# A change to a kernel

A Trainium2 kernel in Tile. Each change is traced through the code before it is run; then its result is given, and at the end why.

## The inputs

From the reference program:

~~~python
kernel_name = 'mk_perceiver_d1_seqx_r2_65d88d'
~~~

The reference program's inputs, by name, type and shape:

~~~text
x: float32 [1, 512, 512]
ctx_1024: float32 [1, 8192, 512]
L0_xattn_Wq: float32 [512, 1024]
L0_xattn_bq: float32 [1024]
L0_xattn_Wk: float32 [512, 1024]
L0_xattn_bk: float32 [1024]
L0_xattn_Wv: float32 [512, 1024]
L0_xattn_bv: float32 [1024]
L0_xattn_Wo: float32 [1024, 512]
L0_xattn_bo: float32 [512]
L0_attn_norm1_w: float32 [512]
L0_attn_norm2_w: float32 [512]
L0_attn_in_proj_w: float32 [2048, 512]
L0_attn_conv_w: float32 [1024, 1, 4]
L0_attn_conv_b: float32 [1024]
L0_attn_x_proj_w: float32 [64, 1024]
L0_attn_dt_proj_w: float32 [1024, 32]
L0_attn_dt_proj_b: float32 [1024]
L0_attn_A_log: float32 [1024, 16]
L0_attn_D: float32 [1024]
L0_attn_out_proj_w: float32 [512, 1024]
L0_attn_w1: float32 [2048, 512]
L0_attn_w3: float32 [2048, 512]
L0_attn_w2: float32 [512, 2048]
L0_ffn_router_w: float32 [16, 512]
L0_ffn_gate_up_w: float32 [16, 512, 1024]
L0_ffn_down_w: float32 [16, 512, 512]
L0_ffn_shared_gate_w: float32 [1024, 512]
L0_ffn_shared_up_w: float32 [1024, 512]
L0_ffn_shared_down_w: float32 [512, 1024]
~~~

## The kernel

This version passes the check below. Parts that the changes do not touch are left out, as marked.

~~~python
from contextlib import ExitStack
import concourse.bass as bass
import concourse.tile as tile
from concourse import mybir
from concourse.masks import make_identity
from concourse._compat import with_exitstack
F16 = mybir.dt.float16
F32 = mybir.dt.float32
AF = mybir.ActivationFunctionType
ALU = mybir.AluOpType
AX = mybir.AxisListType
PSUM = bass.MemoryType.PSUM
DRAM = bass.MemoryType.DRAM
P = 128
NQ = 512
DM = 512
NC4 = DM // P
NPAIR = 8
CH = 512
NCH = 8192 // CH
NT = CH // P
WS = 16.0
WF = 64.0
PSHIFT = 6.93
NOV, MOV = 7, 2
VW = 130
NPASS = NPAIR // 2
NDC = NCH // 2
HQ = NQ // 2
NSTEP = 32
PASSN = 16 * (4 * 2592 + 8 * 406) + 2 * 2592 + 600
LAST = 8000
@with_exitstack
def perceiver_layer(ctx: ExitStack, tc: tile.TileContext, a: dict, out: bass.AP):
    nc = tc.nc
    const = ctx.enter_context(tc.tile_pool(name="const", bufs=1))
    scr = ctx.enter_context(tc.tile_pool(name="scr", bufs=1, space=DRAM))
    ident = const.tile([P, P], F32, name="ident")
    make_identity(nc, ident)
    x_sb = const.tile([P, 4, DM], F32, name="x_sb")
    oT = const.tile([P, 2, NPAIR, NQ], F16, name="oT", tag="big16")
    oTh, oTl = oT[:, 0], oT[:, 1]
    ctx_d = [scr.tile([P, 2, 2, 2, CH], F16, name=f"ctx_d{c}") for c in range(NCH)]
    v_d = [
        [scr.tile([P, 2 * NT, 4, VW], F16, name=f"v_d{g}_{c}") for c in range(NDC)]
        for g in range(NPASS)
    ]
    k_d = [[scr.tile([P, 2, 2 * CH], F16, name=f"k_d{p}_{c}") for c in range(NDC)] for p in range(NPAIR)]
    mlp_d = {
        n: [scr.tile([P, 2, 1024], F16, name=f"{n}_d{i}") for i in range(k)]
        for n, k in (("inp", 8), ("outp", 4), ("w1", 8), ("w3", 8), ("w2", 8), ("rsg", 4), ("rsu", 4), ("rsd", 4), ("Wo", 4))
    }
    y_d = scr.tile([(16 + NOV) * P, DM], F32, name="y_d")
    xd_d = scr.tile([(16 + NOV) * P, 2 * DM], F16, name="xd_d")
    def norm_stats(pool, src, tag):
        st = pool.tile([P, 4, 6], F32, name=f"st_{tag}", tag="st")
        mv = pool.tile([P, 4, 2], F32, name=f"mv_{tag}", tag="mv")
        for i in range(4):
            nc.vector.bn_stats(st[:, i, :], src[:, i, :])
            nc.vector.bn_aggr(mv[:, i, :], st[:, i, :])
        return mv
    def layernorm(pool, dst, src, tag, eps=1e-5):
        mv = norm_stats(pool, src, tag)
        rs = pool.tile([P, 4], F32, name=f"rs_{tag}", tag="rs")
        nc.vector.tensor_scalar(rs, mv[:, :, 1], eps, None, ALU.add)
        nc.scalar.activation(rs, rs, AF.Sqrt)
        nc.vector.reciprocal(rs, rs)
        for i in range(4):
            nc.vector.tensor_scalar(
                dst[:, i, :], src[:, i, :], mv[:, i, 0:1], rs[:, i : i + 1], ALU.subtract, ALU.mult
            )
    def rmsnorm(pool, dst, src, tag, eps=1e-6):
        mv = norm_stats(pool, src, tag)
        ms = pool.tile([P, 4], F32, name=f"ms_{tag}", tag="ms")
        nc.vector.tensor_mul(ms, mv[:, :, 0], mv[:, :, 0])
        nc.vector.tensor_add(ms, ms, mv[:, :, 1])
        nc.vector.tensor_scalar(ms, ms, eps, None, ALU.add)
        nc.scalar.activation(ms, ms, AF.Sqrt)
        nc.vector.reciprocal(ms, ms)
        for i in range(4):
            nc.vector.tensor_scalar(dst[:, i, :], src[:, i, :], ms[:, i : i + 1], None, ALU.mult)
    def transpose_split(src, hi, lo, scale=None, full=None):
        for d in range(NC4):
            pt = bank_j([P, NQ], F32, "pt_x")
            for i in range(4):
                nc.tensor.transpose(pt[:, i * P : (i + 1) * P], src[:, i, d * P : (d + 1) * P], ident)
            if scale is None:
                nc.scalar.copy(hi[:, d, :], pt)
                nc.vector.tensor_tensor(lo[:, d, :], pt, hi[:, d, :], ALU.subtract)
                if full is not None:
                    nc.scalar.copy(full[:, d, :], pt)
            else:
                sc = scale[:, d : d + 1]
                nc.scalar.activation(hi[:, d, :], pt, AF.Copy, scale=sc)
                nc.vector.scalar_tensor_tensor(lo[:, d, :], pt, sc, hi[:, d, :], ALU.mult, ALU.subtract)
    def split_dve(hi, lo, src):
        nc.vector.tensor_copy(hi, src)
        nc.vector.tensor_tensor(lo, src, hi, ALU.subtract)
    nc.scalar.preload_act_table_set("natural_log_exp_and_others")
    late, attn = ExitStack(), ExitStack()
    def R(es, name, bufs):
        return es.enter_context(tc.tile_pool(name=name, bufs=bufs, side="right", reuse_waits="tile"))
    ps_s = ctx.enter_context(tc.tile_pool(name="ps_s", bufs=2, space=PSUM))
    ps_o = ctx.enter_context(tc.tile_pool(name="ps_o", bufs=1, space=PSUM))
    ps_x = ctx.enter_context(tc.tile_pool(name="ps_x", bufs=2, space=PSUM))
    ps_j = ctx.enter_context(tc.tile_pool(name="ps_j", bufs=2, space=PSUM))
    jn = [0, True]
    def bank_j(shape, dtype, name):
        if jn[1]:
            jn[0] += 1
            if jn[0] % 3 == 0:
                return ps_o.tile(shape, dtype, name=name, tag="po1")
        return ps_j.tile(shape, dtype, name=name, tag="pj")
    L = R(late, "late", 1)
    sb1 = R(attn, "a1", 1)
    sb2 = R(attn, "a2", 2)
    sb3 = R(attn, "a3", 3)
    NB = 2
    btiles = []
    for i in range(NB):
        b = L.tile([P, 2, 2 * CH], F16, name=f"kb{i}")
        nc.gpsimd.memset(b[64:128], 0.0)
        nc.gpsimd.memset(b[64:65], WS * 8.0)
        btiles.append(b)
    NQT = 4
    qlms = []
    qhhs = [(L if i == (NPAIR - 1) % NQT else sb1).tile([P, 2, NQ], F16, name=f"qhh{i}") for i in range(NQT)]
    for i in range(NQT):
        t = (L if i == (NPAIR - 1) % NQT else sb1).tile([P, 2, NQ], F16, name=f"qlm{i}")
        nc.gpsimd.memset(t[64:128], 0.0)
        qlms.append(t)
    vss = [sb1.tile([P, 2, 4, VW], F16, name=f"vs{i}") for i in range(3)]
    for t in vss:
        nc.gpsimd.memset(t[:, :, :, 64:65], 0.0)
        nc.gpsimd.memset(t[:, :, :, 129:130], WS)
    bq_sb = sb1.tile([P, NPAIR], F32, name="bq_sb")
    bk_sb = sb1.tile([P, NPAIR], F32, name="bk_sb")
    bv_sb = L.tile([P, NPAIR], F32, name="bv_sb")
    def stage_w(src, n, tag, stage=("wst", 1), bufs=2):
        pool = L if stage[0] in ("k", "v") else sb2
        st = pool.tile([P, NC4, n], F32, name=f"wst_{tag}", tag=stage[0], bufs=stage[1])
        nc.sync.dma_start(st, src)
        return lambda: split_w(st, n, tag, bufs)
    def split_w(st, n, tag, bufs):
        hi = sb2.tile([P, NC4, n], F16, name=f"wh_{tag}", tag=f"wh{tag}", bufs=bufs)
        lo = sb2.tile([P, NC4, n], F16, name=f"wl_{tag}", tag=f"wl{tag}", bufs=bufs)
        nc.scalar.activation(hi, st, AF.Copy, scale=WS)
        nc.vector.scalar_tensor_tensor(lo, st, WS, hi, ALU.mult, ALU.subtract)
        return hi, lo
    def load_w(*x, **k):
        return stage_w(*x, **k)()
    xTh = sb1.tile([P, NC4, NQ], F16, name="xTh")
    xTl = sb1.tile([P, NC4, NQ], F16, name="xTl")
    def first_norm():
        xn = sb2.tile([P, 4, DM], F32, name="xn", tag="runm0", bufs=1)
        layernorm(sb1, xn, x_sb, "ln0")
        transpose_split(xn, xTh, xTl)
        bo_bc = sb2.tile([P, DM], F32, name="bo_bc", tag="t2k", bufs=4)
        nc.sync.dma_start(bo_bc, a["bo"].to_broadcast((P, DM)))
        for i in range(4):
            nc.gpsimd.tensor_tensor(x_sb[:, i, :], x_sb[:, i, :], bo_bc, ALU.add)
    def mm3(ps, wh, wl, xh, xl, n, start=True, stop=True):
        for i in range(n):
            nc.tensor.matmul(ps, lhsT=wh(i), rhs=xh(i), start=start and i == 0, stop=False)
            nc.tensor.matmul(ps, lhsT=wh(i), rhs=xl(i), start=False, stop=False)
            nc.tensor.matmul(ps, lhsT=wl(i), rhs=xh(i), start=False, stop=stop and i == n - 1)
    state = [dict() for _ in range(NPAIR)]
    def qproj(p, w):
        wh, wl = w
        ps = bank_j([P, NQ], F32, f"psq{p}")
        mm3(ps, lambda i: wh[:, i, :], lambda i: wl[:, i, :], lambda i: xTh[:, i, :], lambda i: xTl[:, i, :], NC4)
        q32 = sb2.tile([P, NQ], F32, name="q32", tag="t2k", bufs=4)
        nc.scalar.activation(q32, ps, AF.Identity, bias=bq_sb[:, p : p + 1], scale=1.0 / WS)
        qh = sb2.tile([P, NQ], F16, name="qh", bufs=4)
        ql = sb2.tile([P, NQ], F16, name="ql", bufs=2)
        split_dve(qh, ql, q32)
        return qh, ql
    def qplace(p, qh, ql):
        qhh = qhhs[p % NQT]
        qlm = qlms[p % NQT]
        for hh in range(2):
            s = slice(hh * 64, hh * 64 + 64)
            nc.sync.dma_start(qhh[0:64, hh, :], qh[s])
            nc.sync.dma_start(qhh[64:128, hh, :], qh[s])
            nc.sync.dma_start(qlm[0:64, hh, :], ql[s])
        state[p]["q"] = qhh, qlm
    def ctx_first(c):
        t = []
        for j in (0, 2):
            u = sb3.tile([P, 2, 2, CH], F16, name="ctxc", tag="phl" if c % 2 else "ctxc", bufs=4)
            t.append(u)
            f = sb2.tile([P, 2, CH], F32, name="cf", tag="p32", bufs=3)
# ... lines 193 to 200 left out
    def ctx_load(c):
        t = []
        for j in range(2):
            u = sb3.tile([P, 2, 2, CH], F16, name="ctxc", tag="ctxc", bufs=4)
            nc.sync.dma_start(u, ctx_d[c][:, j])
            t.append(u)
        return t
    def kproj_units(p, c, ct, w, ks):
# ... lines 209 to 216 left out
        hl = sb3.tile([P, 2, CH], F16, name="khl", bufs=4)
# ... lines 218 to 244 left out
    def smax_units(c, i, qh, kh, runm, wide):
        if c == 0:
            runm[i] = sb2.tile([P, 4, 2, CH], F16, name=f"runm{i}", tag=f"runm{i}", bufs=1)
        for q2 in range(2):
            sf = sb3.tile([P, 2, 2, CH], F16, name="sf", bufs=2)
            pss = []
            for qi in range(2):
                qt = 2 * q2 + qi
                for hh in range(2):
                    s = slice(hh * 64, hh * 64 + 64)
                    pool, tag = (ps_s, "pss") if wide and qi else (ps_x, "px")
                    ps = pool.tile([P, CH], F32, name="psx", tag=tag)
# ... lines 257 to 271 left out
    def maxrow_units(p, i, runm):
        runm = runm[i]
        qlm = state[p]["q"][1]
        m = sb2.tile([P, 2, 4], F32, name="mx")
# ... lines 276 to 280 left out
        pt = bank_j([P, P], F32, "ptm")
        nc.tensor.transpose(pt[0:8, :], m.rearrange("p h q -> p (h q)"), ident)
        r = sb2.tile([8, P], F16, name="mrow")
# ... lines 284 to 291 left out
    def main_load(p, c):
        b = btiles[bcount[0] % NB]
        bcount[0] += 1
        kd = k_d[p][c].rearrange("(h d) x n -> d x h n", h=2)
        k = L.tile([P, 2, 2 * CH], F16, name="k", bufs=2)
        nc.sync.dma_start(k[0:64], kd[:, 0])
        nc.sync.dma_start(k[64:128], kd[:, 1])
        nc.sync.dma_start(b[0:64], kd[:, 0])
        v = L.tile([P, 2 * NT, 2, VW], F16, name="v", bufs=3)
        nc.sync.dma_start(v, v_d[p // 2][c][:, :, 2 * (p % 2) : 2 * (p % 2) + 2])
        return k, b, v
    def scores(u, m, ld, sp, alone=False):
# ... lines 304 to 308 left out
        for i in range(2):
# ... lines 310 to 312 left out
            ps = pool.tile([P, 2, HQ], F32, name="pss", tag=tag)
# ... lines 314 to 317 left out
        p32 = sp[0].tile([P, 2, 2, HQ], F32, name="p32", tag="p32", bufs=sp[2])
        phl = sp[1].tile([P, 2, 2, 2, HQ], F16, name="phl", tag="phl", bufs=4)
# ... lines 320 to 330 left out
    def av(po, m, x):
        v, ph, pl = x
        kw = dict(skip_group_check=True)
        for x in range(2):
            for i in range(2):
                t = (m % 4) * 2 + i
                for hh in range(2):
                    vv = v[:, t, hh]
                    for qt in range(2):
                        o, qs = po[hh][:, qt, :], slice(qt * P, (qt + 1) * P)
                        first = m == 0 and i == 0 and qt == 0
                        last = m == NSTEP - 1 and i == 1
# ... lines 343 to 347 left out
    def unit_end(u, po, sp):
        p, h = u
        oq = sp.tile([P, 2, 2, 64], F32, name="oq", tag="oq", bufs=1)
        rl = sp.tile([P, 2, 2], F32, name="rl", tag="rl", bufs=1)
        for hh in range(2):
            nc.scalar.copy(oq[:, :, hh, :], po[hh][:, :, 0:64])
        for hh in range(2):
            nc.vector.reciprocal(rl[:, hh], po[hh][:, :, VW - 1])
            nc.vector.tensor_tensor(oq[:, :, hh, :], po[hh][:, :, 65:129], oq[:, :, hh, :], ALU.add)
        for hh in range(2):
            nc.vector.tensor_tensor(
                oq[:, :, hh, :], oq[:, :, hh, :], rl[:, hh].unsqueeze(2).to_broadcast((P, 2, 64)), ALU.mult
            )
        yield
        pt = bank_j([P, 2, P], F32, "pto")
        for qt in range(2):
            nc.tensor.transpose(pt[:, qt, :], oq[:, qt].rearrange("q h d -> q (h d)"), ident)
        bv = bv_sb[:, p : p + 1]
        qs = slice(h * HQ, (h + 1) * HQ)
        ptf = pt.rearrange("d q n -> d (q n)")
        nc.scalar.activation(oTh[:, p, qs], ptf, AF.Identity, bias=bv)
        nc.vector.scalar_tensor_tensor(oTl[:, p, qs], ptf, bv, oTh[:, p, qs], ALU.add, ALU.subtract)
        yield
    passes = [0]
    def filler():
        side = []
        def pump():
            while side:
                u = next(side[0], None)
                if u is not None:
                    yield u
                    break
                side.pop(0)
        def pass_weights(g):
            pr = (2 * g, 2 * g + 1)
            out = []
            for src, n, tag, bufs in (
                (a["Wk"][pr[0]], P, "k", 4), (a["Wk"][pr[1]], P, "k", 4), (a["Wv"][g], 256, "v", 2),
                (a["Wq"][pr[0]], P, "q", 2), (a["Wq"][pr[1]], P, "q", 2),
            ):
                w = stage_w(src, n, tag, bufs=bufs)
                yield None
                out.append(w())
            yield out[0:2], out[2], out[3:5]
        nw = None
        for g in range(NPASS):
            pr = (2 * g, 2 * g + 1)
            if g == 0:
# ... lines 396 to 401 left out
                wk, wv = [wk0, wk1()], wv()
                nc.sync.dma_start(x_sb, a["x"])
                wq = [stage_w(a["Wq"][p], P, "q", ("v", 3)) for p in pr]
                nc.sync.dma_start(bq_sb, a["bq"])
# ... lines 406 to 453 left out
    def advance(ns):
        while done[0] < ns:
            u = next(fill, None)
            done[0] = 1e12 if u is None else done[0] + u
    PE = {mybir.EngineType.PE}
    ALL = PE | {mybir.EngineType.DVE, mybir.EngineType.Activation}
    def weight_prep():
        zero = sb2.tile([P, 2 * DM], F16, name="zero", tag="t2k", bufs=4)
        nc.gpsimd.memset(zero, 0.0)
        for k in range(16 + NOV):
            nc.sync.dma_start(xd_d[k * P : (k + 1) * P, :], zero)
            if k >= 16 + MOV:
                nc.sync.dma_start(y_d[k * P : (k + 1) * P, :], zero.bitcast(F32))
            if k % 4 == 3 or k == 15 + NOV:
                yield
        blocks = [(name, i, dst) for name in mlp_d for i, dst in enumerate(mlp_d[name])]
        def fetch(j):
            f = sb2.tile([P, 1024], F32, name="mpf", bufs=2)
            nc.sync.dma_start(f, a[blocks[j][0]][:, blocks[j][1]])
            return f
        nf = fetch(0)
        yield
        for j, (name, i, dst) in enumerate(blocks):
            f = nf
            if j + 1 < len(blocks):
                nf = fetch(j + 1)
            yield
            for h in range(2):
                sl = slice(h * 512, h * 512 + 512)
                hl = sb2.tile([P, 2, 512], F16, name="mph", tag="t2k", bufs=4)
                nc.vector.tensor_scalar(hl[:, 0], f[:, sl], WF, None, ALU.mult)
                nc.vector.scalar_tensor_tensor(hl[:, 1], f[:, sl], WF, hl[:, 0], ALU.mult, ALU.subtract)
                nc.sync.dma_start(dst[:, :, sl], hl)
                yield
# ... lines 488 to 490 left out
    NLAST = len(units) - 1
    LEAD = 27500
    loads = {}
    def load(j):
        if j < len(units) * NDC:
            loads[j] = main_load(units[j // NDC][0], j % NDC)
# ... lines 497 to 506 left out
    NFILL = 12 * NSTEP - 6
    rate = ((NPASS - 1) * PASSN + LAST - LEAD) / NFILL
    sp = (sb2, sb3, 3)
    po = []
    def drain():
        pu, pm, px = pend.pop(0)
        if pm == 0:
            po[:] = [ps_o.tile([P, 2, VW], F32, name=f"po{hh}", tag=f"po{hh}") for hh in range(2)]
        av(po, pm, px)
        if pm == NSTEP - 1:
            e = unit_end(pu, po, sp[0])
            next(e)
            enders.append(e)
    for n in range(NLAST * NSTEP):
# ... lines 521 to 527 left out
        if enders and m == 4:
            for _ in enders.pop(0):
                pass
        while len(pend) > (2 if m == 2 else 1):
# ... lines 532 to 539 left out
    while enders:
        for _ in enders.pop(0):
            pass
    attn.close()
# ... lines 544 to 547 left out
    u = units[NLAST]
    ready, tl = False, None
    for m in range(NSTEP):
        n = NLAST * NSTEP + m
        if m % 4 == 0:
            load(n // 4 + 1)
        cur = scores(u, m, loads[n // 4], sp, True)
        while len(pend) > 1:
            drain()
        pend.append((u, m, cur))
        if m == 0:
            tl = tail(tc, a, out, const, scr, ident, x_sb, mlp_d, oT, y_d, xd_d, (ps_s, ps_o, ps_x, bank_j))
        for _ in range(2):
            if m >= 1 and not ready:
                ready = next(tl)
    while pend:
        drain()
    for _ in enders.pop(0):
        pass
    jn[1] = True
    while not ready:
        ready = next(tl)
    late.close()
    for _ in tl:
        pass
def tail(tc, a, out, const, scr, ident, x_sb, mlp_d, oT, y_d, xd_d, psums):
    nc = tc.nc
    IW = 1.0 / WF
    H = 256
    I32 = mybir.dt.int32
    U32 = mybir.dt.uint32
    ps_s, ps_o, ps_x, bank_j = psums
    nacc = [0]
    oTh, oTl = oT[:, 0], oT[:, 1]
    es, M = ExitStack(), ExitStack()
    def pool(st, name, side):
        return st.enter_context(tc.tile_pool(name=name, bufs=1, side=side, reuse_waits="tile"))
    T, F = pool(es, "T", "left"), pool(es, "F", "left")
    m1, m2 = pool(M, "m1", "left"), pool(M, "m2", "left")
    def acc(i):
        if i < 2:
            return ps_s.tile([P, DM], F32, name=f"acc{i}", tag="pss")
        nacc[0] += 1
        if nacc[0] % 3 == 0:
            return ps_o.tile([P, DM], F32, name="acc3", tag="po0")
        return ps_x.tile([P, DM], F32, name="acc4", tag="px")
    def lnexp():
        tc.keep_in_program_order(nc.scalar.preload_act_table_set("natural_log_exp_and_others"))
    def rsqrt(out_, t, n, tag):
        nc.scalar.activation(out_, t, AF.Ln)
        nc.scalar.activation(out_, out_, AF.Exp, scale=-0.5)
        w = T.tile([P, n], F32, name=f"nw_{tag}", tag=f"nwt{n}", bufs=2)
        nc.vector.tensor_mul(w, out_, out_)
        nc.vector.tensor_mul(w, w, t)
        nc.vector.tensor_scalar(w, w, -0.5, 1.5, ALU.mult, ALU.add)
        nc.vector.tensor_mul(out_, out_, w)
    def stats(src, n, tag):
        st = T.tile([P, n, 6], F32, name=f"st_{tag}", tag=f"st{n}", bufs=2)
        mv = T.tile([P, n, 2], F32, name=f"mv_{tag}", tag=f"mv{n}", bufs=2)
        for i in range(n):
            nc.vector.bn_stats(st[:, i, :], src[:, i, :])
            nc.vector.bn_aggr(mv[:, i, :], st[:, i, :])
        return mv
    def small(n, name):
        return T.tile([P, n], F32, name=name, tag=f"sm{n}", bufs=6)
    def transposeT(src, hi, lo, scale=None):
        for dd in (0, 2):
            pt = bank_j([P, 2, H], F32, "pt")
            for d in range(2):
                for i in range(2):
                    nc.tensor.transpose(
                        pt[:, d, i * P : (i + 1) * P], src[:, i, (dd + d) * P : (dd + d + 1) * P], ident
                    )
            if scale is None:
                nc.scalar.copy(hi[:, dd : dd + 2, :], pt)
                nc.vector.tensor_tensor(lo[:, dd : dd + 2, :], pt, hi[:, dd : dd + 2, :], ALU.subtract)
            else:
                for d in range(2):
                    sc = scale[:, dd + d : dd + d + 1]
                    nc.scalar.activation(hi[:, dd + d, :], pt[:, d], AF.Copy, scale=sc)
                    nc.vector.scalar_tensor_tensor(
                        lo[:, dd + d, :], pt[:, d], sc, hi[:, dd + d, :], ALU.mult, ALU.subtract
                    )
    def mm_block(ps, w, j, xh, xl, first=True):
        wr = w.rearrange("p x (b d m) -> p x b d m", b=2, d=NC4)
        for i in range(NC4):
            nc.tensor.matmul(ps, lhsT=wr[:, 0, j, i, :], rhs=xh[:, i, :], start=i == 0, stop=False)
            nc.tensor.matmul(ps, lhsT=wr[:, 0, j, i, :], rhs=xl[:, i, :], start=False, stop=False)
            nc.tensor.matmul(ps, lhsT=wr[:, 1, j, i, :], rhs=xh[:, i, :], start=False, stop=i == NC4 - 1)
    def mm_down(ps, xh, xl, w, j, start, stop):
        wh, wl = w[:, 0, j * 512 : j * 512 + 512], w[:, 1, j * 512 : j * 512 + 512]
        nc.tensor.matmul(ps, lhsT=xh, rhs=wh, start=start, stop=False)
        nc.tensor.matmul(ps, lhsT=xh, rhs=wl, start=False, stop=False)
        nc.tensor.matmul(ps, lhsT=xl, rhs=wh, start=False, stop=stop)
    nw = T.tile([P, 2, NC4], F32, name="nw")
    nc.sync.dma_start(nw[:, 0], a["nw1"])
    nc.sync.dma_start(nw[:, 1], a["nw2"])
    cw = m1.tile([P, 8, 4], F32, name="cw")
    cb = m1.tile([P, 8], F32, name="cb")
    Dv = m1.tile([P, 8], F32, name="Dv")
    Av = m1.tile([P, 8, 16], F32, name="Av")
# ... lines 649 to 652 left out
    one = m1.tile([P, 1], F32, name="one")
    nc.gpsimd.memset(one, 1.0)
    xpf = m2.tile([P, 8, 64], F32, name="xpf", tag="w2k", bufs=5)
    nc.sync.dma_start(xpf, a["xp"])
    xpw = m1.tile([P, 2, 8, 64], F16, name="xpw")
    nc.scalar.activation(xpw[:, 0], xpf, AF.Copy, scale=WF)
    nc.vector.scalar_tensor_tensor(xpw[:, 1], xpf, WF, xpw[:, 0], ALU.mult, ALU.subtract)
    dtw = m1.tile([P, 1024], F16, name="dtw")
    dtx = m1.tile([P, 2, H], F16, name="dtx")
    nc.gpsimd.memset(dtw, 0.0)
    nc.gpsimd.memset(dtx, 0.0)
    nc.gpsimd.memset(dtx[96:98], 1.0)
    for h in range(2):
        sl = slice(h * 512, h * 512 + 512)
        dtf = m2.tile([32, 512], F32, name="dtf", tag="w2k", bufs=5)
        nc.sync.dma_start(dtf, a["dtw"][:, sl])
        nc.scalar.activation(dtw[0:32, sl], dtf, AF.Copy, scale=WF)
        nc.vector.scalar_tensor_tensor(dtw[64:96, sl], dtf, WF, dtw[0:32, sl], ALU.mult, ALU.subtract)
        dbf = m2.tile([1, 512], F32, name="dbf", tag="w2k", bufs=5)
        nc.sync.dma_start(dbf, a["dtb"][:, sl])
        dbh = m2.tile([1, 2, 512], F16, name="dbh", tag="w2k", bufs=5)
        nc.scalar.activation(dbh[:, 0], dbf, AF.Copy, scale=WF)
        nc.vector.scalar_tensor_tensor(dbh[:, 1], dbf, WF, dbh[:, 0], ALU.mult, ALU.subtract)
        nc.sync.dma_start(dtw[96:97, sl], dbh[:, 0])
        nc.sync.dma_start(dtw[97:98, sl], dbh[:, 1])
    nc.scalar.copy(dtw[32:64], dtw[0:32])
    u_sb = T.tile([P, 4, DM], F32, name="u_sb")
    xin = [m1.tile([P, 8, H], F32, name="xin0"), None]
    halo = m1.tile([P, 8, 3], F32, name="halo")
    nc.gpsimd.memset(halo, 0.0)
    carry = m1.tile([P, 8, 16], F32, name="carry")
    nc.gpsimd.memset(carry, 0.0)
    bc_d = [scr.tile([32, H], F32, name=f"bc_d{s}") for s in range(2)]
    def wload(n, i):
        w = F.tile([P, 2, 1024], F16, name="wpm", tag="wpm", bufs=5)
        nc.sync.dma_start(w, mlp_d[n][i])
        return w
    hT = [None, None]
    BC = [None, None]
    def prep(s):
        ts_ = slice(2 * s, 2 * s + 2)
        cols = slice(s * H, s * H + H)
        mv = stats(x_sb[:, ts_, :], 2, f"l1{s}")
        v1, r1, v2, r2 = (small(2, f"{n}{s}") for n in ("v1", "r1", "v2", "r2"))
        nc.vector.tensor_scalar(v1, mv[:, :, 1], 1e-5, None, ALU.add)
        rsqrt(r1, v1, 2, f"a{s}")
        nc.vector.tensor_mul(v2, r1, r1)
        nc.vector.tensor_mul(v2, v2, mv[:, :, 1])
        nc.vector.tensor_scalar(v2, v2, 1e-6, None, ALU.add)
        rsqrt(r2, v2, 2, f"b{s}")
        nc.vector.tensor_mul(r2, r2, r1)
        h = F.tile([P, 2, DM], F32, name="h", tag="h", bufs=1)
# ... lines 705 to 712 left out
        hp = m2.tile([P, 2, NC4, H], F16, name="hT", bufs=2)
# ... lines 714 to 716 left out
        xs = m2.tile([P, 2, 8, H], F16, name="xs")
        xcs = []
        def silu_split(s, i, src):
            for j in range(2):
                e = 2 * i + j
                nc.scalar.activation(xin[s][:, e], src[:, j], AF.Silu, bias=cb[:, e : e + 1])
                nc.scalar.activation(xs[:, 0, e, :], src[:, j], AF.Silu, bias=cb[:, e : e + 1])
            es_ = slice(2 * i, 2 * i + 2)
            nc.vector.tensor_tensor(xs[:, 1, es_, :], xin[s][:, es_], xs[:, 0, es_, :], ALU.subtract)
        for i in range(4):
# ... lines 727 to 730 left out
            xp = m2.tile([P, 2, H + 3], F32, name="xp", bufs=2)
# ... lines 732 to 735 left out
            if s:
                pc = bank_j([P, 2, H], F32, "pc")
                for j in range(2):
                    e = 2 * i + j
                    dg = m2.tile([P, 4, P], F32, name="dg", tag="w2k", bufs=5)
# ... lines 741 to 748 left out
            else:
                xc = m2.tile([P, 2, H], F32, name="xc", tag="w2k", bufs=5)
# ... lines 751 to 771 left out
        xd = m2.tile([64, H], F32, name="xd", tag="w2k", bufs=5)
        nc.scalar.activation(xd, psd, AF.Copy, scale=IW)
# ... lines 774 to 780 left out
    def load_bc(s, k, pool_):
        bf = bc_d[s].rearrange("(o n) t -> o (n t)", o=1)
        for nq in range(4):
            x = pool_.tile([P, 4, H], F32, name=f"bc{k}{nq}")
            o = (k * 16 + nq * 4) * H
            nc.sync.dma_start(x.rearrange("p n t -> p (n t)"), bf[:, o : o + 4 * H].to_broadcast((P, 4 * H)))
            BC[s][k, nq] = x
    dlu = {}
    def delta(s, q):
# ... lines 790 to 793 left out
        w2 = lambda n: m2.tile([P, 2, H], F32, name=n, tag="w2k", bufs=5)
        ex, u1, lg = w2("ex"), w2("u1"), w2("lgu")
        rl = w2("rl")
        nc.scalar.activation(ex, pd, AF.Abs, scale=IW)
        nc.scalar.activation(rl, pd, AF.Relu, scale=IW)
        nc.scalar.activation(ex, ex, AF.Exp, scale=-1.0)
# ... lines 800 to 803 left out
        dl = m2.tile([P, 2, H], F32, name="dl", bufs=2)
        nc.vector.tensor_add(dl, rl, lg)
        du = m2.tile([P, 2, H], F32, name="du", bufs=2)
# ... lines 807 to 811 left out
        zs = m2.tile([P, 2, H], F32, name="zs", bufs=2)
        nc.scalar.activation(zs, pz, AF.Silu, scale=IW)
# ... lines 814 to 816 left out
    def scan(s, b):
        q, j = b // 2, b % 2
        if j == 0:
            dlu[s, q].append(ps_s.tile([P, 2, H], F32, name="py", tag="pss"))
        dl, du, zs, py = dlu[s, q]
# ... lines 822 to 841 left out
    def gate(s, q, yT):
        dl, du, zs, py = dlu.pop((s, q))
        y = m2.tile([P, 2, H], F32, name="y", tag="w2k", bufs=5)
        nc.vector.tensor_mul(y, py, zs)
        nc.scalar.copy(yT[:, 0, 2 * q : 2 * q + 2, :], y)
        nc.vector.tensor_tensor(yT[:, 1, 2 * q : 2 * q + 2, :], y, yT[:, 0, 2 * q : 2 * q + 2, :], ALU.subtract)
    def outproj(s, yT, h2, fill=None):
# ... lines 849 to 862 left out
        h = F.tile([P, 2, DM], F32, name="h", tag="h", bufs=1)
# ... lines 864 to 869 left out
    def ffn(s, h2, names, pm):
        nf = len(mlp_d[names[0]])
        for f2 in range(nf):
            wg, wu, wd = (wload(n, f2) for n in names)
            pg = bank_j([P, 2, H], F32, "pg")
            pu = bank_j([P, 2, H], F32, "pu")
            for j in range(2):
                mm_block(pg[:, j, :], wg, j, h2[:, 0], h2[:, 1])
            for j in range(2):
                mm_block(pu[:, j, :], wu, j, h2[:, 0], h2[:, 1])
            g = F2.tile([P, 2, H], F32, name="g32", bufs=2)
            nc.scalar.activation(g, pg, AF.Silu, scale=IW)
            nc.vector.scalar_tensor_tensor(g, pu, IW, g, ALU.mult, ALU.mult)
            gg = F2.tile([P, 2, 2, H], F16, name="gg", bufs=2)
            nc.scalar.copy(gg[:, 0], g)
            nc.vector.tensor_tensor(gg[:, 1], g, gg[:, 0], ALU.subtract)
            yield
            for i in range(2):
                sl = slice(i * P, (i + 1) * P)
                for j in range(2):
                    k = 2 * f2 + j
                    mm_down(pm[i], gg[:, 0, j, sl], gg[:, 1, j, sl], wd, j, k == 0, k == 2 * nf - 1)
        for i in range(2):
            nc.vector.scalar_tensor_tensor(x_sb[:, 2 * s + i], pm[i], IW, x_sb[:, 2 * s + i], ALU.mult, ALU.add)
        yield
    rwf = T.tile([P, NC4, 16], F32, name="rwf")
    nc.sync.dma_start(rwf, a["rw"])
    rw = T.tile([P, 2, NC4, 16], F16, name="rw")
    nc.scalar.activation(rw[:, 0], rwf, AF.Copy, scale=WF)
    nc.vector.scalar_tensor_tensor(rw[:, 1], rwf, WF, rw[:, 0], ALU.mult, ALU.subtract)
    lg = T.tile([P, 4, 16], F32, name="lg")
    def ln2(s, xT, fill=lambda: None):
        ts_ = slice(2 * s, 2 * s + 2)
        mv = stats(x_sb[:, ts_, :], 2, f"l2{s}")
        v, r = small(2, f"lv{s}"), small(2, f"lr{s}")
        nc.vector.tensor_scalar(v, mv[:, :, 1], 1e-5, None, ALU.add)
        rsqrt(r, v, 2, f"d{s}")
        h = u_sb[:, ts_]
        for i in range(2):
            nc.vector.tensor_scalar(
                h[:, i], x_sb[:, 2 * s + i], mv[:, i, 0:1], r[:, i : i + 1], ALU.subtract, ALU.mult
            )
        fill()
        transposeT(h, xT[:, 0], xT[:, 1])
        fill()
        pl = bank_j([P, 2, 16], F32, "plg")
        for i in range(2):
            sl = slice(i * P, (i + 1) * P)
            n = 0
            for d in range(NC4):
                for x, y in ((0, 0), (0, 1), (1, 0)):
                    nc.tensor.matmul(
                        pl[:, i, :], lhsT=xT[:, x, d, sl], rhs=rw[:, y, d, :], start=n == 0, stop=n == 11
                    )
                    n += 1
        nc.scalar.activation(lg[:, ts_, :], pl, AF.Copy, scale=IW)
    MLP, RS = ("w1", "w3", "w2"), ("rsg", "rsu", "rsd")
    def h2tile():
        return F2.tile([P, 2, NC4, H], F16, name="h2", bufs=2)
    def wo_proj(s):
        w = [wload("Wo", i) for i in range(4)]
        for i in range(2 * s, 2 * s + 2):
            px = bank_j([P, DM], F32, "pwo")
            sl = slice(i * P, (i + 1) * P)
            for k in range(8):
                mm_down(px, oTh[:, k, sl], oTl[:, k, sl], w[k // 2], k % 2, k == 0, k == 7)
            nc.vector.scalar_tensor_tensor(x_sb[:, i, :], px, IW, x_sb[:, i, :], ALU.mult, ALU.add)
            yield
    for _ in wo_proj(0):
# ... lines 939 to 945 left out
    dAs = [m3.tile([P, 4, H + 1], F32, name=f"dA{i}") for i in range(3)]
    hss = [m3.tile([P, 4, H + 1], F32, name=f"hs{i}") for i in range(3)]
    for t in dAs + hss:
        nc.gpsimd.memset(t[:, :, 0:1], 0.0)
    dD = m3.tile([P, 8, P], F32, name="dD")
    for e in range(8):
        nc.scalar.activation(dD[:, e], ident, AF.Copy, scale=Dv[:, e : e + 1])
    h2s = [h2tile() for _ in range(2)]
    for _ in wo_proj(1):
        pass
    xin[1] = const.tile([P, 2, 8, H], F32, name="xin1", tag="big16")[:, 0]
    p1 = prep(1)
    yTs = [m3.tile([P, 2, 8, H], F16, name="yT", bufs=2)]
    seq = [(s, q) for s in range(2) for q in range(4)]
    ml = None
    for i, (s, q) in enumerate(seq):
# ... lines 962 to 966 left out
        if (s, q) == (1, 0):
            outproj(0, yTs[-1], h2s[0])
            ml = ffn(0, h2s[0], MLP, [acc(3), acc(3)])
            yTs.append(m3.tile([P, 2, 8, H], F16, name="yT", bufs=2))
# ... lines 971 to 987 left out
    M.close()
    G, g2 = pool(es, "G", "left"), pool(es, "g2", "left")
    def pieces(src):
        ws = []
        for t, n in (("gu", 4), ("dn", 2)):
            for k in range(n):
                f = g2.tile([P, 1024], F32, name="wef", bufs=6)
                nc.sync.dma_start(f, src(t, slice(k * 1024, k * 1024 + 1024)))
                if t == "gu":
                    w = g2.tile([P, 2, 1024], F16, name="we", bufs=18)
                else:
                    w = F.tile([P, 2, 1024], F16, name="wpm", tag="wpm", bufs=5)
                nc.scalar.activation(w[:, 0], f, AF.Copy, scale=WF)
                nc.vector.scalar_tensor_tensor(w[:, 1], f, WF, w[:, 0], ALU.mult, ALU.subtract)
                ws.append(w)
        return ws
    def expert(e):
        return pieces(lambda t, sl: a[t][:, e, sl])
    def overflow(r):
        return pieces(lambda t, sl: a[t][:, bass.ds(r, 1), sl].rearrange("p o n -> p (o n)"))
    lt = G.tile([P, P], F16, name="lt")
    ones = G.tile([P, P], F16, name="ones")
    nc.gpsimd.memset(ones, 1.0)
    nc.gpsimd.memset(lt, 1.0)
    nc.gpsimd.affine_select(
        out=lt, in_=lt, pattern=[[1, P]], compare_op=ALU.is_gt, fill=0.0, base=0, channel_multiplier=-1
    )
    id16 = G.tile([P, P], F16, name="id16")
    nc.vector.tensor_copy(id16, ident)
    io16 = G.tile([P, 16], F32, name="io16")
    nc.gpsimd.iota(io16, pattern=[[1, 16]], base=0, channel_multiplier=0, allow_small_or_imprecise_dtypes=True)
    one16 = G.tile([P, 16], F32, name="one16")
    nc.gpsimd.memset(one16, 1.0)
    mlp1 = ffn(1, h2s[1], MLP, [acc(0), acc(1)])
    next(mlp1)
    xT0 = h2tile()
    ln2(0, xT0, lambda: next(mlp1))
    for _ in mlp1:
        pass
    xT1 = h2tile()
    rs0 = ffn(0, xT0, RS, [acc(3), acc(3)])
    ln2(1, xT1, lambda: next(rs0, None))
    xf = const.tile([P, 4, 2, DM], F16, name="xf", tag="big16")
    nc.scalar.copy(xf[:, :, 0, :], u_sb)
    nc.vector.tensor_tensor(xf[:, :, 1, :], u_sb, xf[:, :, 0, :], ALU.subtract)
    mx = G.tile([P, 4, 8], F32, name="mx8")
    ix = G.tile([P, 4, 8], U32, name="ix8")
    for i in range(4):
        nc.vector.max(mx[:, i, :], lg[:, i, :])
        nc.vector.max_index(ix[:, i, :], mx[:, i, :], lg[:, i, :])
    ef = G.tile([P, 4, 2], F32, name="ef")
    nc.vector.tensor_copy(ef, ix[:, :, 0:2])
    gt = G.tile([P, 4, 2], F32, name="gt")
    nc.scalar.activation(gt, mx[:, :, 0:2], AF.Sigmoid)
    oh = G.tile([P, 2, 4, 16], F32, name="oh")
    iob = io16.unsqueeze(1).to_broadcast((P, 4, 16))
# ... lines 1044 to 1047 left out
    oht = G.tile([P, 4, 16], F16, name="oht")
    nc.vector.tensor_add(oht, oh[:, 0], oh[:, 1])
    next(rs0, None)
    prk = bank_j([P, 5, 16], F32, "prk")
    for i in range(5):
        n = min(i, 4)
# ... lines 1054 to 1059 left out
    rk = G.tile([P, 5, 16], F32, name="rk")
    nc.vector.tensor_copy(rk, prk)
    ov = G.tile([P, 16], F32, name="ov")
    nc.vector.tensor_scalar(ov, rk[:, 4, :], 128.0, None, ALU.is_gt)
    for th in (256.0, 384.0):
        nc.vector.scalar_tensor_tensor(ov, rk[:, 4, :], th, ov, ALU.is_gt, ALU.add)
    inc = G.tile([P, 16], F32, name="inc")
    nc.vector.tensor_tensor_scan(inc, one16, ov, 0.0, ALU.mult, ALU.add)
    ahi = G.tile([P, 16], F32, name="ahi")
    nc.vector.tensor_sub(ahi, inc, ov)
    nc.vector.tensor_sub(ahi, ahi, io16)
    nc.vector.tensor_scalar(ahi, ahi, 128.0, 15.0 * P, ALU.mult, ALU.add)
    sl3 = G.tile([P, 4, 16], F32, name="sl3")
    nc.vector.tensor_scalar(sl3, rk[:, 0:4, :], 128.0, None, ALU.is_ge)
    nc.vector.tensor_mul(sl3, sl3, ahi.unsqueeze(1).to_broadcast((P, 4, 16)))
    nc.vector.tensor_add(sl3, sl3, rk[:, 0:4, :])
    e128 = G.tile([P, 16], F32, name="e128")
    nc.vector.tensor_scalar(e128, io16, 128.0, None, ALU.mult)
    nc.vector.tensor_add(sl3, sl3, e128.unsqueeze(1).to_broadcast((P, 4, 16)))
    sf_ = G.tile([P, 2, 4], F32, name="slf")
    tmp = G.tile([P, 2, 4, 16], F32, name="tmp")
    for j in range(2):
        nc.vector.tensor_mul(tmp[:, j], oh[:, j], sl3)
        nc.vector.tensor_reduce(sf_[:, j], tmp[:, j], axis=AX.X, op=ALU.add)
    sg = G.tile([P, 2, 4], U32, name="sg")
    nc.vector.tensor_copy(sg, sf_)
    ct = G.tile([P, NOV, 16], F32, name="ct")
    nc.vector.tensor_tensor(
        ct,
        inc.unsqueeze(1).to_broadcast((P, NOV, 16)),
        io16[:, 0:NOV].unsqueeze(2).to_broadcast((P, NOV, 16)),
        ALU.is_le,
    )
    oid = G.tile([P, NOV + 1], F32, name="oid")
    nc.vector.tensor_reduce(oid[:, 0:NOV], ct, axis=AX.X, op=ALU.add)
    nc.vector.tensor_scalar(oid[:, 0:NOV], oid[:, 0:NOV], 15.0, None, ALU.min)
    nc.vector.tensor_copy(oid[:, NOV : NOV + 1], inc[:, 15:16])
    oii = G.tile([P, NOV + 1], I32, name="oii")
    nc.vector.tensor_copy(oii, oid)
    sent = []
    for i in range(4):
        for j in range(2):
            d = nc.gpsimd.indirect_dma_start(
                out=xd_d[:], out_offset=bass.IndirectOffsetOnAxis(ap=sg[:, j, i : i + 1], axis=0),
                in_=xf[:, i].rearrange("p x d -> p (x d)"), in_offset=None,
            )
            for o in sent:
                tc.declare_no_dep(d.ins, o.ins, reason="every slot is one token's: the rows differ")
            sent.append(d)
    def moe_in(k):
        xd = g2.tile([P, 2, NC4, P], F16, name="xd", bufs=3)
        r = nc.gpsimd.dma_start(xd, xd_d[k * P : (k + 1) * P, :].rearrange("t (x d m) -> t x d m", x=2, d=NC4))
        for o in sent:
            tc.add_manual_dep(
                r.ins, o.ins.name, mybir.DependencyInfo(mybir.DependencyClass.Sync, mybir.DependencyReason.DATA),
                reason="rows of every scatter",
            )
        pt = bank_j([P, 2, NC4, P], F16, "pxd")
        for x in range(2):
            for d in range(NC4):
                nc.tensor.transpose(pt[:, x, d, :], xd[:, x, d, :], id16)
        xk = g2.tile([P, 2, NC4, P], F16, name="xk", bufs=2)
        nc.scalar.copy(xk, pt)
        return xk
    def moe_up(xk, ws, mid):
        pg = bank_j([P, 512], F32, "pmg")
        pu = bank_j([P, 512], F32, "pmu")
        for d in range(NC4):
            if d == 2 and mid:
                mid()
            for n, (x, y) in enumerate(((0, 0), (0, 1), (1, 0))):
                for o, ps in ((0, pg), (512, pu)):
                    nc.tensor.matmul(
                        ps, lhsT=xk[:, x, d, :], rhs=ws[d][:, y, o : o + 512],
                        start=d == 0 and n == 0, stop=d == 3 and n == 2,
                    )
        g = F2.tile([P, 512], F32, name="mg", tag="g32", bufs=2)
        nc.scalar.activation(g, pg, AF.Silu, scale=IW)
        nc.vector.scalar_tensor_tensor(g, pu, IW, g, ALU.mult, ALU.mult)
        gg = F2.tile([P, 2, 512], F16, name="mgg", tag="gg", bufs=2)
        nc.scalar.copy(gg[:, 0], g)
        nc.vector.tensor_tensor(gg[:, 1], g, gg[:, 0], ALU.subtract)
        return gg
    def moe_turn(gg):
        pt = bank_j([P, 2, NC4, P], F16, "pmt")
        for x in range(2):
            for c in range(NC4):
                nc.tensor.transpose(pt[:, x, c, :], gg[:, x, c * P : (c + 1) * P], id16)
        gT = g2.tile([P, 2, NC4, P], F16, name="mgT", bufs=2)
        nc.vector.tensor_copy(gT, pt)
        return gT
    def moe_down(k, gT, ws):
        py = acc(k % 4)
        for c in range(NC4):
            for n, (x, y) in enumerate(((0, 0), (0, 1), (1, 0))):
                nc.tensor.matmul(
                    py, lhsT=gT[:, x, c, :],
                    rhs=ws[4 + c // 2][:, y, (c % 2) * 512 : (c % 2) * 512 + 512],
                    start=c == 0 and n == 0, stop=c == 3 and n == 2,
                )
        yo = g2.tile([P, DM], F32, name="myo", tag="yo", bufs=4)
        nc.scalar.activation(yo, py, AF.Copy, scale=IW)
        nc.gpsimd.dma_start(y_d[k * P : (k + 1) * P, :], yo)
    def moe(ks, weights):
        xk = moe_in(ks[0])
        prev = None
        turned = []
        for k in ks:
            ws = weights(k)
            gg = moe_up(xk, ws, prev and (lambda: turned.append(moe_turn(prev[1]))))
            if k < ks[-1]:
                xk = moe_in(k + 1)
            if prev:
                moe_down(prev[0], turned.pop(), prev[2])
            prev = k, gg, ws
        moe_down(prev[0], moe_turn(prev[1]), prev[2])
    regs = [nc.sync.value_load(oii[0:1, k : k + 1], min_val=0, max_val=15) for k in range(NOV)]
    for _ in rs0:
        pass
    for _ in ffn(1, xT1, RS, [acc(3), acc(3)]):
        pass
    moe(range(16 + MOV), lambda k: expert(k) if k < 16 else overflow(regs[k - 16]))
    total = nc.values_load(oii[0:1, NOV : NOV + 1], min_val=0, max_val=NOV)
    with tc.If(total > MOV):
        moe(range(16 + MOV, 16 + NOV), lambda k: overflow(regs[k - 16]))
    for i in range(4):
        for j in range(2):
            yg = g2.tile([P, DM], F32, name="yg", tag="yo", bufs=4)
            nc.gpsimd.indirect_dma_start(
                out=yg, out_offset=None, in_=y_d[:],
                in_offset=bass.IndirectOffsetOnAxis(ap=sg[:, j, i : i + 1], axis=0),
            )
            nc.vector.scalar_tensor_tensor(
                x_sb[:, i, :], yg, gt[:, i, j : j + 1], x_sb[:, i, :], ALU.mult, ALU.add
            )
        nc.sync.dma_start(out[:, i, :], x_sb[:, i, :])
    es.close()
_OUTS = [((P, 4, DM), "float32")]
def _arrange(i):
    import numpy as np
    f = lambda n: np.asarray(i[n])
    col = lambda v: v.reshape(-1, P).T
    kt = lambda w, n: w.reshape(NC4, P, -1, n).transpose(2, 1, 0, 3)
    blk = lambda w: w.reshape(NC4, P, -1, P).transpose(1, 2, 0, 3).reshape(P, -1, 1024)
    row = lambda w: w.reshape(-1, P, DM).transpose(1, 0, 2).reshape(P, -1, 1024)
    gu = f("L0_ffn_gate_up_w").reshape(16, NC4, P, 1024).transpose(2, 0, 1, 3).reshape(P, 16, 4096)
    dn = f("L0_ffn_down_w").reshape(16, NC4, P, DM).transpose(2, 0, 1, 3).reshape(P, 16, 2048)
    return {
        "x": f("x")[0].reshape(4, P, DM).transpose(1, 0, 2),
        "ctx": f("ctx_1024")[0].T.reshape(NC4, P, NCH, CH).transpose(2, 1, 0, 3),
        "Wq": kt(f("L0_xattn_Wq"), P),
        "Wk": kt(f("L0_xattn_Wk"), P),
        "Wv": kt(f("L0_xattn_Wv"), 256),
        "bq": col(f("L0_xattn_bq")),
        "bk": col(f("L0_xattn_bk")),
        "bv": col(f("L0_xattn_bv")),
        "bo": f("L0_xattn_bo").reshape(1, DM),
        "Wo": row(f("L0_xattn_Wo")),
        "nw1": col(f("L0_attn_norm1_w")),
        "nw2": col(f("L0_attn_norm2_w")),
        "inp": blk(f("L0_attn_in_proj_w").T),
        "cw": f("L0_attn_conv_w").reshape(8, P, 4).transpose(1, 0, 2),
        "cb": col(f("L0_attn_conv_b")),
        "xp": f("L0_attn_x_proj_w").T.reshape(8, P, 64).transpose(1, 0, 2),
        "dtw": f("L0_attn_dt_proj_w").T,
        "dtb": f("L0_attn_dt_proj_b").reshape(1, 1024),
        "A": f("L0_attn_A_log").reshape(8, P, 16).transpose(1, 0, 2),
        "D": col(f("L0_attn_D")),
        "outp": row(f("L0_attn_out_proj_w").T),
        "w1": blk(f("L0_attn_w1").T),
        "w3": blk(f("L0_attn_w3").T),
        "w2": row(f("L0_attn_w2").T),
        "rw": f("L0_ffn_router_w").T.reshape(NC4, P, 16).transpose(1, 0, 2),
        "gu": gu,
        "dn": dn,
        "rsg": blk(f("L0_ffn_shared_gate_w").T),
        "rsu": blk(f("L0_ffn_shared_up_w").T),
        "rsd": row(f("L0_ffn_shared_down_w").T),
    }
def kernel(**inputs):
    import numpy as _np
    import concourse.bacc as _bacc
    import concourse.tile as _tile
    from concourse import mybir as _mybir
    from concourse.bass_utils import run_bass_kernel_spmd as _run
    nc = _bacc.Bacc("TRN2", target_bir_lowering=False, num_devices=1)
    arrays, args = {}, {}
    for name, v in _arrange(inputs).items():
        v = _np.ascontiguousarray(v)
        arrays[f"in_{name}_dram"] = v
        args[name] = nc.dram_tensor(f"in_{name}_dram", v.shape, _mybir.dt.from_np(v.dtype), kind="ExternalInput").ap()
    out = nc.dram_tensor("out_0_dram", (P, 4, DM), F32, kind="ExternalOutput").ap()
# ... lines 1252 to 1254 left out
    got = r.results[0]["out_0_dram"]
    return _np.ascontiguousarray(got.transpose(1, 0, 2)).reshape(1, NQ, DM)
~~~

## The check

Each version is built for the chip and then run in the instruction-level simulator with its race detector on. The run must end, and the outputs must be finite and agree with the reference within bounds. A version can fail by a data race, a semaphore race, a deadlock, NaN or inf, wrong values, a read of memory that it has not written, or a refusal by the build. The simulator fills memory that was never written with NaN and refuses most reads of bytes that still belong to an earlier tile. Tile gives a tile its slot at its first write; tiles of one tag take their slots in the order in which the code first writes them, while other ready work may be reordered; a deadlock over slots is found when the kernel is built.

## Change 1, to the kernel above

~~~diff
--- before.py
+++ after.py
@@ -30,6 +30,7 @@
 NSTEP = 32
 PASSN = 16 * (4 * 2592 + 8 * 406) + 2 * 2592 + 600
 LAST = 8000
+XR = 2 * DM + 4
 @with_exitstack
 def perceiver_layer(ctx: ExitStack, tc: tile.TileContext, a: dict, out: bass.AP):
     nc = tc.nc
@@ -50,8 +51,8 @@
         n: [scr.tile([P, 2, 1024], F16, name=f"{n}_d{i}") for i in range(k)]
         for n, k in (("inp", 8), ("outp", 4), ("w1", 8), ("w3", 8), ("w2", 8), ("rsg", 4), ("rsu", 4), ("rsd", 4), ("Wo", 4))
     }
-    y_d = scr.tile([(16 + NOV) * P, DM], F32, name="y_d")
-    xd_d = scr.tile([(16 + NOV) * P, 2 * DM], F16, name="xd_d")
+    sum_d = scr.tile([NQ + P, DM], F32, name="sum_d")
+    xd_d = scr.tile([(16 + NOV) * P, XR], F16, name="xd_d")
     def norm_stats(pool, src, tag):
         st = pool.tile([P, 4, 6], F32, name=f"st_{tag}", tag="st")
         mv = pool.tile([P, 4, 2], F32, name=f"mv_{tag}", tag="mv")
@@ -460,12 +461,16 @@
     def weight_prep():
         zero = sb2.tile([P, 2 * DM], F16, name="zero", tag="t2k", bufs=4)
         nc.gpsimd.memset(zero, 0.0)
+        none = sb2.tile([P, 2, 1], mybir.dt.int32, name="none", bufs=1)
+        nc.gpsimd.memset(none, 0)
+        nc.gpsimd.iota(none[:, 0], pattern=[[0, 1]], base=NQ, channel_multiplier=1)
         for k in range(16 + NOV):
-            nc.sync.dma_start(xd_d[k * P : (k + 1) * P, :], zero)
-            if k >= 16 + MOV:
-                nc.sync.dma_start(y_d[k * P : (k + 1) * P, :], zero.bitcast(F32))
+            rows = slice(k * P, (k + 1) * P)
+            nc.sync.dma_start(xd_d[rows, 0 : 2 * DM], zero)
+            nc.sync.dma_start(xd_d[rows, 2 * DM : XR], none.rearrange("p a o -> p (a o)").bitcast(F16))
             if k % 4 == 3 or k == 15 + NOV:
                 yield
+        nc.sync.dma_start(sum_d[NQ : NQ + P, :], zero.bitcast(F32))
         blocks = [(name, i, dst) for name in mlp_d for i, dst in enumerate(mlp_d[name])]
         def fetch(j):
             f = sb2.tile([P, 1024], F32, name="mpf", bufs=2)
@@ -556,7 +561,7 @@
             drain()
         pend.append((u, m, cur))
         if m == 0:
-            tl = tail(tc, a, out, const, scr, ident, x_sb, mlp_d, oT, y_d, xd_d, (ps_s, ps_o, ps_x, bank_j))
+            tl = tail(tc, a, out, const, scr, ident, x_sb, mlp_d, oT, sum_d, xd_d, (ps_s, ps_o, ps_x, bank_j))
         for _ in range(2):
             if m >= 1 and not ready:
                 ready = next(tl)
@@ -570,7 +575,7 @@
     late.close()
     for _ in tl:
         pass
-def tail(tc, a, out, const, scr, ident, x_sb, mlp_d, oT, y_d, xd_d, psums):
+def tail(tc, a, out, const, scr, ident, x_sb, mlp_d, oT, sum_d, xd_d, psums):
     nc = tc.nc
     IW = 1.0 / WF
     H = 256
@@ -1027,9 +1032,10 @@
     xT1 = h2tile()
     rs0 = ffn(0, xT0, RS, [acc(3), acc(3)])
     ln2(1, xT1, lambda: next(rs0, None))
-    xf = const.tile([P, 4, 2, DM], F16, name="xf", tag="big16")
-    nc.scalar.copy(xf[:, :, 0, :], u_sb)
-    nc.vector.tensor_tensor(xf[:, :, 1, :], u_sb, xf[:, :, 0, :], ALU.subtract)
+    xf = const.tile([P, 4, XR], F16, name="xf", tag="big16")
+    nc.scalar.copy(xf[:, :, 0:DM], u_sb)
+    nc.vector.tensor_tensor(xf[:, :, DM : 2 * DM], u_sb, xf[:, :, 0:DM], ALU.subtract)
+    nc.gpsimd.iota(xf[:, :, 2 * DM : 2 * DM + 2].bitcast(I32), pattern=[[1, 4], [0, 1]], base=0, channel_multiplier=4)
     mx = G.tile([P, 4, 8], F32, name="mx8")
     ix = G.tile([P, 4, 8], U32, name="ix8")
     for i in range(4):
@@ -1097,18 +1103,20 @@
     oii = G.tile([P, NOV + 1], I32, name="oii")
     nc.vector.tensor_copy(oii, oid)
     sent = []
-    for i in range(4):
-        for j in range(2):
+    for j in range(2):
+        nc.vector.tensor_scalar(xf[:, :, XR - 2 : XR].bitcast(F32), gt[:, :, j : j + 1], IW, None, ALU.mult)
+        for i in range(4):
             d = nc.gpsimd.indirect_dma_start(
                 out=xd_d[:], out_offset=bass.IndirectOffsetOnAxis(ap=sg[:, j, i : i + 1], axis=0),
-                in_=xf[:, i].rearrange("p x d -> p (x d)"), in_offset=None,
+                in_=xf[:, i], in_offset=None,
             )
             for o in sent:
                 tc.declare_no_dep(d.ins, o.ins, reason="every slot is one token's: the rows differ")
             sent.append(d)
+    slot = {}
     def moe_in(k):
-        xd = g2.tile([P, 2, NC4, P], F16, name="xd", bufs=3)
-        r = nc.gpsimd.dma_start(xd, xd_d[k * P : (k + 1) * P, :].rearrange("t (x d m) -> t x d m", x=2, d=NC4))
+        xd = g2.tile([P, XR], F16, name="xd", bufs=4)
+        r = nc.gpsimd.dma_start(xd, xd_d[k * P : (k + 1) * P, :])
         for o in sent:
             tc.add_manual_dep(
                 r.ins, o.ins.name, mybir.DependencyInfo(mybir.DependencyClass.Sync, mybir.DependencyReason.DATA),
@@ -1117,9 +1125,11 @@
         pt = bank_j([P, 2, NC4, P], F16, "pxd")
         for x in range(2):
             for d in range(NC4):
-                nc.tensor.transpose(pt[:, x, d, :], xd[:, x, d, :], id16)
+                o = x * DM + d * P
+                nc.tensor.transpose(pt[:, x, d, :], xd[:, o : o + P], id16)
         xk = g2.tile([P, 2, NC4, P], F16, name="xk", bufs=2)
         nc.scalar.copy(xk, pt)
+        slot[k] = xd[:, 2 * DM : 2 * DM + 2].bitcast(U32), xd[:, 2 * DM + 2 : XR].bitcast(F32)
         return xk
     def moe_up(xk, ws, mid):
         pg = bank_j([P, 512], F32, "pmg")
@@ -1158,8 +1168,12 @@
                     start=c == 0 and n == 0, stop=c == 3 and n == 2,
                 )
         yo = g2.tile([P, DM], F32, name="myo", tag="yo", bufs=4)
-        nc.scalar.activation(yo, py, AF.Copy, scale=IW)
-        nc.gpsimd.dma_start(y_d[k * P : (k + 1) * P, :], yo)
+        row, gate_ = slot.pop(k)
+        nc.scalar.activation(yo, py, AF.Copy, scale=gate_)
+        nc.gpsimd.indirect_dma_start(
+            out=sum_d[:], out_offset=bass.IndirectOffsetOnAxis(ap=row, axis=0), in_=yo, in_offset=None,
+            compute_op=ALU.add,
+        )
     def moe(ks, weights):
         xk = moe_in(ks[0])
         prev = None
@@ -1178,21 +1192,12 @@
         pass
     for _ in ffn(1, xT1, RS, [acc(3), acc(3)]):
         pass
+    nc.sync.dma_start(sum_d[0:NQ].rearrange("(p i) d -> p i d", i=4), x_sb)
     moe(range(16 + MOV), lambda k: expert(k) if k < 16 else overflow(regs[k - 16]))
     total = nc.values_load(oii[0:1, NOV : NOV + 1], min_val=0, max_val=NOV)
     with tc.If(total > MOV):
         moe(range(16 + MOV, 16 + NOV), lambda k: overflow(regs[k - 16]))
-    for i in range(4):
-        for j in range(2):
-            yg = g2.tile([P, DM], F32, name="yg", tag="yo", bufs=4)
-            nc.gpsimd.indirect_dma_start(
-                out=yg, out_offset=None, in_=y_d[:],
-                in_offset=bass.IndirectOffsetOnAxis(ap=sg[:, j, i : i + 1], axis=0),
-            )
-            nc.vector.scalar_tensor_tensor(
-                x_sb[:, i, :], yg, gt[:, i, j : j + 1], x_sb[:, i, :], ALU.mult, ALU.add
-            )
-        nc.sync.dma_start(out[:, i, :], x_sb[:, i, :])
+    nc.sync.dma_start(out, sum_d[0:NQ].rearrange("(p i) d -> p i d", i=4))
     es.close()
 _OUTS = [((P, 4, DM), "float32")]
 def _arrange(i):
~~~

### Trace

1. Hunks in order.
- `XR = 2*DM + 4 = 1028` F16 per row (2056 bytes).
- `y_d` becomes `sum_d` [640, 512] F32; `xd_d` widens to [2944, 1028].
- `weight_prep`: new I32 tile `none` [P,2,1], memset then iota on GpSimd; a second DMA per k into columns 1024:1028; `sum_d[512:640]` zeroed.
- The `tail` call and signature are renamed.
- `xf` becomes [P,4,1028] in tag `big16`; iota writes columns 1024:1026.
- Scatter loop is j-outer; VectorE writes `gt*IW` into columns 1026:1028 before each j.
- `moe_in`: `xd` [P,1028], bufs 4; `slot[k]` keeps views of `xd`.
- `moe_down`: `scale=gate_`; an indirect accumulating DMA into `sum_d`.
- `x_sb` seeds `sum_d[0:512]`; the gather loop goes; a DRAM-to-DRAM copy writes `out`.

2. Space and alignment. `big16` holds `oT` at 2*8*512*2 = 16384 bytes; `xf` is 4*2056 = 8224 bytes, so the slot does not grow. `xd` grows from 3*2048 = 6144 to 4 slots of about 2080, roughly 2 KiB more; the pools `m3` and `F2` are created in left-out lines, so no total can be formed. 2056 = 4*514, and the byte offsets 2048 and 2052 are multiples of 4. The 4-byte views of `xf` and `xd` are aligned, with a row step of 514 words. `ix`-style views have last dim 2 F16, giving one 4-byte element each.

3. The filler rows. Is `none[:, 0]` written in order after the memset? Both are GpSimd instructions on one tile; the Trainium skill ("GPSIMD Engine Reference") says consecutive Pool instructions are no barrier between cores, but each partition belongs to the same core in both, and Tile tracks the overlap. Result: word 0 = 512 + p, word 1 = 0, which reads as gate 0.0. The DMA moves 8 contiguous bytes per row, source and destination both F16, so the sync queue does no cast. The low half of 512+p lies in 0x0200..0x027F, a subnormal F16, never NaN. `zero` is read once more after the last yield of the loop. Tag `t2k` has 4 slots, but the release depends on all accessors. In the old code the last reader sat at k = 22, directly before that same yield, so the hold lengthens by one pump of the generator. Could four `t2k` tiles wait behind it? Allocations between two pumps could wait for the slot held by `zero`. The other three slots keep cycling, and the zeroing DMA depends only on the memset, so no cycle forms from the printed lines; the pumping is in left-out lines.

4. Token index. Pattern `[[1,4],[0,1]]`, multiplier 4: value 4p + i. The seed uses `"(p i) d -> p i d"`, so row 4p + i holds `x_sb[p, i]`. p=0,i=0 gives row 0; p=64,i=2 gives 258; p=127,i=3 gives 511. The final copy uses the same view into `out` [P,4,DM]. The mappings agree. As F16 halves, the values 0..511 are subnormal or zero.

5. Gate field. `gt` is written by the Sigmoid before the scatter loop. For j=0, VectorE writes the gate, then four scatters read `xf[:, i]` whole. For j=1, the write overlaps bytes those four DMAs read. Does `declare_no_dep` remove that order? It is applied only between `d.ins` and `o.ins`, both DMAs; the write-after-read edge from the VectorE instruction to the DMAs stays. All 1028 columns are written before the first scatter: copy, subtract, iota, gate. The low half of the fp32 gate may form a NaN pattern when seen as F16. Only DMAs (`xf` to `xd_d`, `xd_d` to `xd`) carry these bytes under that dtype; the transposes read offsets `x*512 + d*128`, at most 896:1024, and never reach them. With 1024 gate words, about 1 in 32 has F16 exponent bits all set in the low half. No arithmetic touches them as F16 and they do not reach the output; the Trainium skill does not say that a plain copy treats such a pattern specially.

6. Scatter against the filler writes. The first scatter keeps its tracked dependency on the `weight_prep` writes of `xd_d`, including the new 8-byte ones, since `out=xd_d[:]` covers the tile. Slots are unique per (token, j), as the unchanged `sg` logic gives. `moe_in` retains its manual Sync edges to all eight scatters.

7. `xd` slots. `xd(k)` now lives until the scatter in `moe_down(k)`. Order: `moe_in(0)`; k=0: up(0), in(1); k=1: up(1), in(2), down(0); k=2: up(2), in(3), down(1); k=3: in(4), down(2). At in(4), tiles 2, 3 are live, 1 is released by down(1) traced earlier, 0 long before. At most three are live (k-1, k, k+1), against 4 slots. Last trip k=17: no `moe_in`, down(16), then down(17). Inside the `If`, ks = 18..22 is self-contained, with `slot` filled and popped within the block. No slot cycle arises on the GpSimd queue: the load of k+1 needs a slot freed by down(k-2) or earlier, already ahead of it.

8. Operands in `moe_down`. `py` partitions are slots t of block k, as `lhsT=gT[:, x, c, :]` has the slot on its free axis; `xd` partitions are rows t of the same block. `gate_` is a [P,1] F32 SBUF scale, the form `transpose_split` uses with `AF.Copy`, and the ScalarE pointer operand is legal. `yo = py * gt * IW`, equal to the old `(py*IW)*gt` up to rounding; IW is a power of two. Empty slots: input zero, Silu(0)*0 = 0, `py` = 0, gate 0, added into row 512 + t, which was zeroed, so no NaN fill is read.

9. The accumulating scatter. The Trainium skill ("DMA: Bandwidth & Descriptors") puts accumulation on GpSimd, requires unique indices within one DMA, and warns that an accumulate beside another access to the same bytes loses writes. Unique within block k? A token's two experts differ; a block holds one expert, or one overflow block of one expert; filler rows 512 + t are distinct by partition and above 511. So indices are unique and below 640. Between blocks: a token is added twice, by two DMAs, and filler rows by many. Each names `out=sum_d[:]`, and no `declare_no_dep` is applied to them, so Tile draws a write-after-write edge from each to the one before, and from the first to the seed and the zeroing. This is a tracked dependency, not queue order. The original gathers relied on the same tracking for `y_d[:]`.

10. Seed and end. The seed DMA follows `ffn(1, ...)` and `rs0`, whose last instructions write `x_sb`, so it reads the finished residual. The removed loop carried the reads of `y_d` after the `If`; the final copy reads `sum_d[0:512]` and depends on writers inside and before the block. When `total <= MOV`, blocks 18..22 hold no tokens, and skipping them omits only zeros.

11. Weighing. No fault certain on every schedule was found. The riskiest new access is the accumulating scatter into `sum_d`; it is closed by `out=sum_d[:]` under Tile's tracking with no edge removed, by `base=NQ, channel_multiplier=1` for unique filler rows, and by the zeroing of `sum_d[NQ : NQ + P]`. Possible but unshown: a finiteness check on F16-viewed gate halves, a refusal for space or for an index view with a long row, or successive scatters left unordered. The forecast is a pass.

Verdict before the run: it passes the check (chance of passing: 66 in 100).

### Result

The version produced NaN or inf.

~~~text
NonfiniteError: xf_32455 has 2 nan elements, 0.0015199416342412452%
~~~

## Trying a fix

Steps 5 and 11 named this: `xf_32455` is the scatter's `in_=xf[:, i]`. Its 128 * 1028 = 131584 F16 elements make 2 NaN the printed 0.00152 percent, from low gate halves. The row's carriers need a 4-byte float dtype, in `xd_d` and all its DMAs.

~~~diff
--- before.py
+++ after.py
@@ -53,5 +53,5 @@
     }
     sum_d = scr.tile([NQ + P, DM], F32, name="sum_d")
-    xd_d = scr.tile([(16 + NOV) * P, XR], F16, name="xd_d")
+    xd_d = scr.tile([(16 + NOV) * P, XR // 2], F32, name="xd_d")
     def norm_stats(pool, src, tag):
         st = pool.tile([P, 4, 6], F32, name=f"st_{tag}", tag="st")
@@ -467,6 +467,6 @@
         for k in range(16 + NOV):
             rows = slice(k * P, (k + 1) * P)
-            nc.sync.dma_start(xd_d[rows, 0 : 2 * DM], zero)
-            nc.sync.dma_start(xd_d[rows, 2 * DM : XR], none.rearrange("p a o -> p (a o)").bitcast(F16))
+            nc.sync.dma_start(xd_d[rows, 0:DM], zero.bitcast(F32))
+            nc.sync.dma_start(xd_d[rows, DM : XR // 2], none.rearrange("p a o -> p (a o)").bitcast(F32))
             if k % 4 == 3 or k == 15 + NOV:
                 yield
@@ -1109,5 +1109,5 @@
             d = nc.gpsimd.indirect_dma_start(
                 out=xd_d[:], out_offset=bass.IndirectOffsetOnAxis(ap=sg[:, j, i : i + 1], axis=0),
-                in_=xf[:, i], in_offset=None,
+                in_=xf[:, i].bitcast(F32), in_offset=None,
             )
             for o in sent:
@@ -1117,5 +1117,5 @@
     def moe_in(k):
         xd = g2.tile([P, XR], F16, name="xd", bufs=4)
-        r = nc.gpsimd.dma_start(xd, xd_d[k * P : (k + 1) * P, :])
+        r = nc.gpsimd.dma_start(xd.bitcast(F32), xd_d[k * P : (k + 1) * P, :])
         for o in sent:
             tc.add_manual_dep(
~~~

Each row is 514 F32 words on both sides, still 2056 bytes, with no cast. Gates are finite as F32. A pair of finite F16 values has an upper half of magnitude at most 0x7BFF, below the 0x7F80 that F32 inf or NaN needs, and the indices read as tiny subnormals. Space and slot counts stay. The run stopped at a scatter, so the accumulating writes to `sum_d` are untested and carry most of the remaining risk. Chance of passing: 80 in 100.

The patched version passed the check.

The run confirms that the scatter passes once the row is viewed as F32, and that the accumulating writes to `sum_d` pass too; the patched version was not run on a chip. The patch moves the same bytes, so it only quiets the check, and it gives up nothing of the change. "need a 4-byte float dtype" is too narrow: an integer dtype holds no NaN either. No run tested the four hunks singly.

## Why change 1 failed

The deciding rule comes from the check, which lists "NaN or inf" as a failure beside its demand for finite outputs: patterns are counted under the dtype of the view, even for a DMA source. Before the change these rows held only finite F16 activations. The Trainium skill ("DMA: Bandwidth & Descriptors") calls an ordinary copy a memcpy and a cast a difference of dtypes, so only the checker objects.

The trace in hindsight. Step 5 found the bytes and the rate ("about 1 in 32", so about 4 in the 128 gate words of one scatter) and then dismissed them: "No arithmetic touches them as F16 and they do not reach the output". That answers for the chip, while the verdict belongs to the simulator. It assumed that finiteness is tested only on arithmetic operands and outputs, though the check lists "NaN or inf" as a failure without limiting it to those. `xf` declared F16, the `.bitcast(F32)` write and `in_=xf[:, i]` over all 1028 columns were printed, and at that rate a NaN pattern was close to certain.

Step 11 named the fault but ranked it as "Possible but unshown", below the accumulating scatter. The patched version passed with that scatter, `bufs=4` and the `t2k` hold unchanged. The counts in steps 2, 4 and 7 hold on recount.

To carry over. When a change packs words of another dtype into a float tile by `bitcast` and a DMA moves the whole row under the tile's dtype, estimate how many of its elements read as NaN or inf under that dtype. One such element can fail the simulator's finiteness check even if no arithmetic reads it, so an expected count of several makes a failure close to certain.
